# A change to a kernel

A Trainium2 kernel in raw Bass. Each change is traced through the code before it is run; then its result is given, and at the end why.

## The inputs

From the reference program:

~~~python
kernel_name = 'mk_conv_preact_d1_conv_nchw512_a931c7'
_drawn_inputs = setup_inputs
def setup_inputs(seed: int = 0):
    np.random.seed(seed)
    _w = jnp.asarray
    def _rec_inputs():
        import jax
        import jax.numpy as jnp
        _gk = jax.random.key(seed)
        x = -7.109e-05 + 0.9999 * jax.random.normal(jax.random.fold_in(_gk, 1), (8, 512, 128, 128), jnp.float32)
        return x
    x = _rec_inputs()
    def _L0_conv_setup():
        import jax, jax.numpy as jnp
        import numpy as np
        GROUPS = 32
        C = 512
        CG = C // GROUPS
        B, H, W = (8, 128, 128)
        EPS = 1e-05
        def _gn(x, w, b):
            m = jnp.mean(x, axis=(2, 3), keepdims=True)
            v = jnp.mean((x - m) ** 2, axis=(2, 3), keepdims=True)
            xn = (x - m) * jax.lax.rsqrt(v + EPS)
            return xn * w[None, :, None, None] + b[None, :, None, None]
        def _conv1x1(x, w, b):
            return jnp.einsum('nchw,oc->nohw', x, w) + b[None, :, None, None]
        key = jax.random.key(seed)
        ks = jax.random.split(key, 12)
        s = lambda k, shape: jax.random.normal(k, shape, dtype=jnp.float32) * 0.05
        return {'x': jax.random.normal(ks[0], (B, C, H, W), dtype=jnp.float32), 'w_cc': s(ks[1], (CG, 2 * CG)), 'b_cc': s(ks[2], (CG,)), 'gn1_w': jnp.ones((CG,), jnp.float32), 'gn1_b': jnp.zeros((CG,), jnp.float32), 'w_s1': s(ks[3], (CG, CG)), 'b_s1': s(ks[4], (CG,)), 'w_ph': s(ks[5], (CG, CG)), 'b_ph': s(ks[6], (CG,)), 'w_pw': s(ks[7], (CG, CG)), 'b_pw': s(ks[8], (CG,)), 'w_s3': s(ks[9], (CG, CG, 3, 3)), 'b_s3': s(ks[10], (CG,)), 'gn2_w': jnp.ones((CG,), jnp.float32), 'gn2_b': jnp.zeros((CG,), jnp.float32)}
    _L0_conv_all = _L0_conv_setup()
    _L0_conv_in = {k: v for k, v in _L0_conv_all.items() if k in ('w_cc', 'b_cc', 'gn1_w', 'gn1_b', 'w_s1', 'b_s1', 'w_ph', 'b_ph', 'w_pw', 'b_pw', 'w_s3', 'b_s3', 'gn2_w', 'gn2_b', )}
    del _L0_conv_all
    return {
        "x": x,
        "L0_conv_w_cc": _L0_conv_in["w_cc"],
        "L0_conv_b_cc": _L0_conv_in["b_cc"],
        "L0_conv_gn1_w": _L0_conv_in["gn1_w"],
        "L0_conv_gn1_b": _L0_conv_in["gn1_b"],
        "L0_conv_w_s1": _L0_conv_in["w_s1"],
        "L0_conv_b_s1": _L0_conv_in["b_s1"],
        "L0_conv_w_ph": _L0_conv_in["w_ph"],
        "L0_conv_b_ph": _L0_conv_in["b_ph"],
        "L0_conv_w_pw": _L0_conv_in["w_pw"],
        "L0_conv_b_pw": _L0_conv_in["b_pw"],
        "L0_conv_w_s3": _L0_conv_in["w_s3"],
        "L0_conv_b_s3": _L0_conv_in["b_s3"],
        "L0_conv_gn2_w": _L0_conv_in["gn2_w"],
        "L0_conv_gn2_b": _L0_conv_in["gn2_b"],
    }
def setup_inputs(seed=0):
    import zlib
    import numpy as np
    out = dict(_drawn_inputs(seed))
    spreads = {'L0_conv_gn1_w': (1.0, 0.2),
     'L0_conv_gn1_b': (0.0, 0.8),
     'L0_conv_gn2_w': (1.0, 0.6),
     'L0_conv_gn2_b': (0.0, 0.8)}
    factors = {'L0_conv_w_s1': 22.983,
     'L0_conv_b_s1': 8.0,
     'L0_conv_w_ph': 8.0,
     'L0_conv_b_ph': 8.0,
     'L0_conv_w_pw': 8.0,
     'L0_conv_b_pw': 8.0,
     'L0_conv_b_s3': 64.0}
    for name, (base, spread) in spreads.items():
        noise = np.random.default_rng([zlib.crc32(name.encode()), seed]).standard_normal(out[name].shape)
        drawn = base * np.exp(spread * noise) if base else spread * noise
        out[name] = jnp.asarray(drawn.astype(out[name].dtype))
    for name, factor in factors.items():
        out[name] = (out[name] * factor).astype(out[name].dtype)
    return out
~~~

## The kernel

This version passes the check below. Parts that the changes do not touch are left out, as marked.

~~~python
from contextlib import ExitStack
import concourse.bass as bass
from concourse import mybir
F32 = mybir.dt.float32
BF16 = mybir.dt.bfloat16
ALU = mybir.AluOpType
ACT = mybir.ActivationFunctionType
AX_X = mybir.AxisListType.X
P = 128
N, C, HT, W = 8, 512, 128, 128
CG = 16
RB = P // CG
NB = HT // RB
GROUPS = N * C // CG
PIX = HT * W
WP = W + 2
UNITS = GROUPS // 2
XS = 4
EPS = 1e-5
KW = 3
HALO = 2 * CG * KW
HALF = 2
BB = 4
RUN = (NB - 2) * WP + W
W_LOADS = 6
PER = 4
def conv_attention(nc, x, by_channel, wconv, same_channel, row_masks, halo_mask, out):
    x_g = x.rearrange("n (g c) (b r) w -> (n g) r c b w", c=CG, r=RB)
    out_g = out.rearrange("n (g c) (b r) w -> (n g) r c b w", c=CG, r=RB)
    with ExitStack() as ctx:
        def sb(name, shape, dt=F32):
            return ctx.enter_context(nc.sbuf_tensor(name, shape, dt))
        def psum(name, shape):
            return ctx.enter_context(nc.psum_tensor(name, shape, F32))
        def sem(name):
            return ctx.enter_context(nc.semaphore(name))
        xt = sb("xt", [P, XS, 2, NB, W])
        gated = sb("gated", [P, 2, 2, NB, WP])
        halo = sb("halo", [HALO, 2, 2, NB * WP])
        sp_buf = sb("sp_buf", [P, 4, NB, W])
        junk = sb("junk", [P, 3, NB * W], BF16)
        weights = sb("weights", [P, by_channel.shape[1]])
        whalo_in = sb("whalo_in", [HALO, CG])
        masks = sb("masks", [P, 3, RB])
        hmask = sb("hmask", [HALO, RB])
        mask_pix = sb("mask_pix", [P, RB])
        W_conv = sb("W_conv", [P, KW, P])
        w_part = sb("w_part", [P, 2, KW, P])
        W_halo = sb("W_halo", [HALO, P])
        W_s1h = sb("W_s1h", [P, P])
        W_s1w = sb("W_s1w", [P, P])
        W_rows = sb("W_rows", [P, P])
# ... lines 53 to 59 left out
        M_chan = sb("M_chan", [P, P])
        S_chan = sb("S_chan", [P, P])
        sums = sb("sums", [P, 2, 2, NB])
# ... lines 63 to 73 left out
        negm = sb("negm", [P, 4, 2])
# ... lines 75 to 81 left out
        cgate = sb("cgate", [P, 2, 2])
        kfac = sb("kfac", [P, 4, 2])
        consts = sb("consts", [P, 8])
        ssum2 = sb("ssum2", [P, 4, 2])
        share2 = sb("share2", [P, 4, 2])
        negm2 = sb("negm2", [P, 4])
        ssq2 = sb("ssq2", [P, 4])
        var2_e = sb("var2_e", [P, 4])
        rstd2 = sb("rstd2", [P, 4])
        scale2 = sb("scale2", [P, 4])
        bias2 = sb("bias2", [P, 4])
        conv_ps = psum("conv_ps", [P, 2, HALF * BB, W])
        norm_ps = psum("norm_ps", [P, 512])
        pos_ps = psum("pos_ps", [P, 512])
        gn2_ps = psum("gn2_ps", [P, 512])
        cw_ps = psum("cw_ps", [P, 512])
        w_in = sem("w_in")
        w_dve = sem("w_dve")
        w_pe = sem("w_pe")
        w_pool = sem("w_pool")
        x_in = [[sem(f"x_in{s}{j}") for j in range(2)] for s in range(XS)]
        halo_in = [[sem(f"halo_in{s}{j}") for j in range(2)] for s in range(2)]
        stored = [sem(f"stored{s}") for s in range(4)]
        sums_done = sem("sums_done")
        tot_done = sem("tot_done")
# ... lines 107 to 120 left out
        mod_done = sem("mod_done")
        conv_mm = sem("conv_mm")
        evac = sem("evac")
        mean2_mm = sem("mean2_mm")
        maxima_mm = sem("maxima_mm")
        negm2_done = sem("negm2_done")
        sq2_done = sem("sq2_done")
# ... lines 128 to 138 left out
        cgn = sem("cgn")
        cgate_done = sem("cgate_done")
        kfac_done = sem("kfac_done")
        def later(n, first):
            return not isinstance(n, int) or n >= first
        def real(u):
            return not isinstance(u, int) or 0 <= u < UNITS
        def turns(eng, body):
            first, last = 1, (UNITS - 4) // PER
            for t in range(-3, first * PER):
                body(t, t % PER)
            with eng.Fori(first, last) as turn:
                for q in range(PER):
                    body(turn * PER + q, q)
            for t in range(last * PER, UNITS + 1):
                body(t, t % PER)
# ... lines 155 to 160 left out
        wconv_rep = wconv_rep.rearrange("p (kw kh o) -> p kw kh o", kw=KW, kh=3)
        V = {n: vec[:, i:i + 1] for i, n in enumerate(_VECS)}
        MAXIMA = slice(2, 2 + 2 * RB)
        VAR2 = slice(2, 3)
        block = ctx.enter_context(nc.Block())
        @block.sync
        def _(sp):
            sp.dma_start(weights[:].rearrange("p k -> p () k"), by_channel.rearrange("c k -> c () k").to_broadcast(
                [CG, RB, by_channel.shape[1]])).then_inc(w_in, 16)
            hv = wconv.rearrange("c (kw kh o) -> (c kw) kh o", kw=KW, kh=3)
            sp.dma_start(whalo_in[0:HALO // 2, :], hv[:, 0, :]).then_inc(w_in, 16)
            sp.dma_start(whalo_in[HALO // 2:HALO, :], hv[:, 2, :]).then_inc(w_in, 16)
            sp.dma_start(S_chan[:, :], same_channel).then_inc(w_in, 16)
            sp.dma_start(masks[:], row_masks).then_inc(w_in, 16)
            sp.dma_start(hmask[:, :], halo_mask).then_inc(w_in, 16)
            def body(t, q):
                u, s = t - 1, (q - 1) % XS
                v, vs = t + 3, (q + 3) % XS
                h, hs = t + 1, (q + 1) % 2
                def group(rows, n):
                    size = CG * PIX
                    at = n * size if isinstance(n, int) else sp.snap(n * size)
                    first = rows[0, 0]
                    return [bass.AP(tensor=first.tensor, offset=at + r * W, ap=[list(d) for d in first.ap])
                            for r in range(RB)]
                def load(j):
                    if real(v):
                        come = group(x_g, 2 * v + j)
                        if later(v, XS):
                            sp.wait_ge(final, 2 * (v - XS) + j + 1)
                        for r in range(RB):
                            sp.dma_start(xt[r:P:RB, vs, j], come[r]).then_inc(x_in[vs][j], 16)
                def store(j):
                    if real(u):
                        g = 2 * (s % 2) + j
                        to = group(out_g, 2 * u + j)
                        sp.wait_ge(final, 2 * u + j + 1)
                        for r in range(RB):
                            sp.dma_start(to[r], sp_buf[r:P:RB, g]).then_inc(stored[g], 16)
                def halo_rows(j):
                    if real(h):
                        flat = gated[:, hs, j].rearrange("p b w -> p (b w)")
                        sp.wait_ge(mod_done, 2 * h + j + 1)
                        for side in range(2):
                            row = RB - 1 if side == 0 else 0
                            src = flat[row:P:RB, 0:NB * WP]
                            at = 0 if side == 0 else WP
                            shifts = bass.AP(tensor=src.tensor, offset=src.offset + at,
                                             ap=[list(src.ap[0]), [1, KW], [1, RUN]])
                            to = WP if side == 0 else 0
                            sp.dma_start(halo[side * CG * KW:(side + 1) * CG * KW, hs, j, to:to + RUN],
                                         shifts).then_inc(halo_in[hs][j], 16)
                load(0)
                store(0)
                halo_rows(0)
                halo_rows(1)
                load(1)
                store(1)
            turns(sp, body)
            for g in range(4):
                sp.wait_ge(stored[g], 16 * RB * (GROUPS // 4))
        @block.gpsimd
        def _(pool):
            nc.gpsimd.memset(M_all[:, :], 1.0 / (CG * PIX)).then_inc(w_pool, 1)
            for i, value in enumerate((-0.5, 1.0 / (NB * W), 1.0, EPS)):
                nc.gpsimd.memset(consts[:, 2 * i:2 * i + 2], value).then_inc(w_pool, 1)
            nc.gpsimd.memset(halo[:], 0.0).then_inc(w_pool, 1)
            pool.wait_ge(w_pool, 6)
            pool.wait_ge(w_in, 16 * W_LOADS)
            def rstd2_power(u, s, j):
                g = 2 * (s % 2) + j
# ... lines 232 to 269 left out
            def gate_products(u, s, j):
                d = s % 2
                if j == 0:
                    pool.wait_ge(ghr_done, u + 1)
                    pool.wait_ge(gates_done, 4 * u + 4)
                    if later(u, 2):
                        pool.wait_ge(conv_mm, 4 * (u - 2) + 4)
                nc.gpsimd.tensor_tensor(gated[:, d, j, :, 1:1 + W],
                                        gate_w[:, d, j].unsqueeze(1).to_broadcast([P, NB, W]),
                                        gate_hr[:, d, j].unsqueeze(2).to_broadcast([P, NB, W]),
                                        ALU.mult).then_inc(gp_done, 1)
# ... lines 281 to 307 left out
        @block.scalar
        def _(act):
            act.wait_ge(w_in, 16 * W_LOADS)
            act.wait_ge(w_pool, 6)
            def evacuate(u, s, h):
                j, k = h // 2, h % 2
                g = 2 * (s % 2) + j
                act.wait_ge(conv_mm, 4 * u + h + 1)
                if k == 0:
                    if later(u, 2):
                        act.wait_ge(stored[g], 8 * RB * (u - s % 2))
                nc.scalar.activation(sp_buf[:, g, k * 8:k * 8 + 8], conv_ps[:, h % 2], ACT.Identity,
                                     bias=V["b_s3"], accum_out=ssum2[:, g, k:k + 1]).then_inc(evac, 1)
            def square2(u, s, j):
                g = 2 * (s % 2) + j
                n = 2 * u + j
                if j == 0:
                    act.wait_ge(mean2_mm, 2 * u + 1)
                else:
                    act.wait_ge(mean2_mm, 2 * u + 2)
                if later(n, 4):
                    act.wait_ge(sig2, n - 3)
                nc.scalar.activation(share2[:, g], gn2_ps[:, 0:2], ACT.Copy, scale=-1.0,
                                     accum_out=negm2[:, g:g + 1]).then_inc(negm2_done, 1)
                act.wait_ge(negm2_done, n + 1)
                act.wait_ge(evac, 2 * n + 2)
                if later(n, 1):
                    act.wait_ge(sq2_done, n)
                nc.scalar.activation(junk[:, 2], sp_buf[:, g].rearrange("p b w -> p (b w)"), ACT.Square,
                                     bias=negm2[:, g:g + 1], accum_out=ssq2[:, g:g + 1]).then_inc(sq2_done, 1)
            def variance2(u, s, j):
                g = 2 * (s % 2) + j
                n = 2 * u + j
                act.wait_ge(var2_mm, n + 1)
                if later(n, 4):
                    act.wait_ge(rstd2_done, n - 3)
                nc.scalar.activation(var2_e[:, g:g + 1], gn2_ps[:, VAR2], ACT.Identity,
                                     bias=consts[:, 6:7]).then_inc(var2_done, 1)
            def spatial_gate(u, s, j):
                g = 2 * (s % 2) + j
                n = 2 * u + j
                act.wait_ge(rstd2_done, n + 1)
                if later(n, 4):
                    act.wait_ge(sig2, n - 3)
                nc.scalar.activation(scale2[:, g:g + 1], rstd2[:, g:g + 1], ACT.Copy,
                                     scale=V["gn2_w"]).then_inc(aff2, 1)
                act.wait_ge(aff2, 2 * n + 1)
                nc.scalar.activation(bias2[:, g:g + 1], negm2[:, g:g + 1], ACT.Identity,
                                     scale=scale2[:, g:g + 1], bias=V["gn2_b"]).then_inc(aff2, 1)
                act.wait_ge(aff2, 2 * n + 2)
                act.wait_ge(sq2_done, n + 1)
                flat = sp_buf[:, g].rearrange("p b w -> p (b w)")
                nc.scalar.activation(flat, flat, ACT.Sigmoid, scale=scale2[:, g:g + 1],
                                     bias=bias2[:, g:g + 1]).then_inc(sig2, 1)
            def body(t, q):
                a, sa = t + 1, (q + 1) % XS
                da = sa % 2
                b, sb_ = t - 1, (q - 1) % XS
                if real(b):
                    evacuate(b, sb_, 3)
                if real(a):
                    act.wait_ge(mean_mm, a + 1)
                    if later(a, 4):
# ... lines 371 to 377 left out
                        nc.scalar.activation(junk[:, j], xt[:, sa, j].rearrange("p b w -> p (b w)"), ACT.Square,
                                             bias=negm[:, sa, j:j + 1],
                                             accum_out=ssq[:, da, j:j + 1]).then_inc(sq_done, 1)
                if real(b):
                    square2(b, sb_, 1)
                if real(t):
                    evacuate(t, q, 0)
                if real(a):
                    pos = pos_ps[:, 0:2 * (NB + W)].rearrange("p (j n) -> p j n", j=2)
                    act.wait_ge(pos_mm, a + 1)
# ... lines 388 to 393 left out
                    for j in range(2):
                        nc.scalar.activation(gate_w[:, da, j], pos[:, j, NB:NB + W], ACT.Sigmoid,
                                             scale=rstd[:, sa, j:j + 1], bias=b_pos[:, 1:2]).then_inc(gates_done, 1)
                if real(b):
                    variance2(b, sb_, 1)
                if real(t):
                    evacuate(t, q, 1)
                if real(b):
                    spatial_gate(b, sb_, 1)
                if real(t):
                    square2(t, q, 0)
                if real(t):
                    evacuate(t, q, 2)
                    variance2(t, q, 0)
                    spatial_gate(t, q, 0)
                if real(a):
                    act.wait_ge(cgn, 9 * a + 9)
                    if later(a, 2):
                        act.wait_ge(kfac_done, a - 1)
# ... lines 413 to 415 left out
        def _(dve):
            made = [0]
            def link(ins):
                made[0] += 1
                ins.then_inc(w_dve, 1)
                dve.wait_ge(w_dve, made[0])
            dve.wait_ge(w_in, 16 * W_LOADS)
            def expand(dst, rep, mask, parts=P):
                link(nc.vector.tensor_tensor(dst.rearrange("p (o r) -> p o r", r=RB),
                                             rep.unsqueeze(2).to_broadcast([parts, CG, RB]),
                                             mask.unsqueeze(1).to_broadcast([parts, CG, RB]), ALU.mult))
            for kw in range(KW):
                expand(W_conv[:, kw], wconv_rep[:, kw, 1], masks[:, 1])
                for i, kh in enumerate((0, 2)):
                    expand(w_part[:, i, kw], wconv_rep[:, kw, kh], masks[:, kh])
                    link(nc.vector.tensor_tensor(W_conv[:, kw], W_conv[:, kw], w_part[:, i, kw], ALU.add))
            expand(W_halo[:, :], whalo_in[:, :], hmask[:, :], HALO)
            expand(W_s1h[:, :], ws1_rep[:, :], masks[:, 1])
            expand(W_ph[:, :], wph_rep[:, :], masks[:, 1])
            expand(W_pw[:, :], wpw_rep[:, :], masks[:, 1])
            expand(W_gmp[:, :], wcc_rep[:, 1], masks[:, 1])
            for dst, rep in ((W_s1w, ws1_rep[:, :]), (W_gap, wcc_rep[:, 0])):
                link(nc.vector.tensor_scalar(dst[:, :].rearrange("p (o r) -> p o r", r=RB),
                                             rep.unsqueeze(2).to_broadcast([P, CG, RB]), 1.0 / RB, None, ALU.mult))
            link(nc.vector.tensor_scalar(M_chan[:, :], S_chan[:, :], 1.0 / PIX, None, ALU.mult))
            link(nc.vector.tensor_scalar(mask_pix[:, :], masks[:, 1], float(PIX), None, ALU.mult))
            dve.wait_ge(w_pe, 1)
            link(nc.vector.tensor_copy(W_rows_m[:, :], pos_ps[:, 0:P]))
            link(nc.vector.tensor_copy(W_cols_m[:, :], pos_ps[:, P:2 * P]))
            link(nc.vector.tensor_scalar(W_rows[:, :], pos_ps[:, 0:P], 1.0 / W, None, ALU.mult))
            link(nc.vector.tensor_scalar(W_cols[:, :], pos_ps[:, P:2 * P], 1.0 / NB, None, ALU.mult))
            link(nc.vector.tensor_tensor(b_pos[:, :], pos_ps[:, 2 * P:2 * P + 2], vec[:, 4:6], ALU.add))
            for s in range(2):
                for col in (0, WP - 1):
                    link(nc.vector.memset(gated[:, s, :, :, col:col + 1], 0.0))
            def finish(u, s, j):
                g = 2 * (s % 2) + j
                n = 2 * u + j
# ... lines 454 to 460 left out
            def body(t, q):
# ... lines 462 to 487 left out
                def modulate(j):
                    if real(a):
                        dve.wait_ge(gp_done, 2 * a + j + 1)
                        nc.vector.scalar_tensor_tensor(gated[:, da, j, :, 1:1 + W], xt[:, sa, j],
                                                       negm[:, sa, j:j + 1], gated[:, da, j, :, 1:1 + W],
                                                       ALU.add, ALU.mult).then_inc(mod_done, 1)
                row_sums(0)
                if real(a):
# ... lines 496 to 540 left out
            turns(dve, body)
        @block.tensor
        def _(pe):
            pe.wait_ge(w_dve, 24)
            nc.tensor.matmul(pos_ps[:, 0:P], W_s1h[:, :], W_ph[:, :], start=True, stop=True)
            nc.tensor.matmul(pos_ps[:, P:2 * P], W_s1w[:, :], W_pw[:, :], start=True, stop=True)
            nc.tensor.matmul(pos_ps[:, 2 * P:2 * P + 1], W_ph[:, :], V["b_s1"], start=True, stop=True)
            nc.tensor.matmul(pos_ps[:, 2 * P + 1:2 * P + 2], W_pw[:, :], V["b_s1"], start=True,
                             stop=True).then_inc(w_pe, 1)
            pe.wait_ge(w_dve, 29)
            pe.wait_ge(w_pool, 6)
            pos = pos_ps[:, 0:2 * (NB + W)].rearrange("p (j n) -> p j n", j=2)
            def mm(ps, lhsT, rhs, start=True, stop=True):
                return nc.tensor.matmul(ps, lhsT, rhs, start=start, stop=stop)
            def body(t, q):
# ... lines 556 to 558 left out
                def mean():
                    if real(a):
                        pe.wait_ge(tot_done, a + 1)
                        if later(a, 1):
                            pe.wait_ge(var_done, a)
                        mm(norm_ps[:, 0:2], M_all[:, :], tot[:, da]).then_inc(mean_mm, 1)
                def maxima():
                    if real(a):
                        pe.wait_ge(mxx_done, a + 1)
                        if later(a, 1):
                            pe.wait_ge(ch_done, a)
                        mm(cw_ps[:, MAXIMA], M_chan[:, :], maxima_in[:, da]).then_inc(maxima_mm, 1)
                def mean2(u, s, j):
                    if real(u):
                        n = 2 * u + j
                        pe.wait_ge(evac, 2 * n + 2)
                        if later(n, 1):
                            pe.wait_ge(var2_done, n)
                        mm(gn2_ps[:, 0:2], M_chan[:, :], ssum2[:, 2 * (s % 2) + j]).then_inc(mean2_mm, 1)
                def var2(u, s, j):
                    if real(u):
                        g = 2 * (s % 2) + j
                        n = 2 * u + j
                        pe.wait_ge(sq2_done, n + 1)
                        pe.wait_ge(negm2_done, n + 1)
                        mm(gn2_ps[:, VAR2], M_chan[:, :], ssq2[:, g:g + 1]).then_inc(var2_mm, 1)
                def variance():
                    if real(a):
                        pe.wait_ge(sq_done, 2 * a + 2)
                        pe.wait_ge(negm_done, a + 1)
                        mm(norm_ps[:, 2:4], M_all[:, :], ssq[:, da]).then_inc(var_mm, 1)
                def positions():
                    if real(a):
                        pe.wait_ge(sums_done, 2 * a + 2)
                        pe.wait_ge(fold4_done, 2 * a + 2)
                        pe.wait_ge(negm_done, a + 1)
                        if later(a, 1):
                            pe.wait_ge(gates_done, 4 * a)
                        shift = negm[:, sa].unsqueeze(2)
                        mm(pos[:, :, 0:NB], W_rows[:, :], sums[:, da], stop=False)
                        mm(pos[:, :, 0:NB], W_rows_m[:, :], shift.to_broadcast([P, 2, NB]), start=False)
                        for i in range(4):
                            mm(pos[:, :, NB:NB + W], W_cols[:, :], fold4[:, da, :, i], start=i == 0, stop=False)
                        mm(pos[:, :, NB:NB + W], W_cols_m[:, :], shift.to_broadcast([P, 2, W]),
                           start=False).then_inc(pos_mm, 1)
                def channel():
                    if real(a):
                        pe.wait_ge(cin, 3 * a + 3)
                        pe.wait_ge(gmx_done, a + 1)
                        mm(cw_ps[:, 0:2], W_gap[:, :], gap_n[:, da], stop=False)
                        mm(cw_ps[:, 0:2], W_gmp[:, :], gmx_n[:, da], start=False).then_inc(ch_mm, 1)
                def conv(h, first, last):
                    if not real(t):
                        return
                    j, k = h // 2, h % 2
                    d = q % 2
                    if first == 0:
                        pe.wait_ge(mod_done, 2 * t + j + 1)
                        if later(4 * t + h, 2):
                            pe.wait_ge(evac, 4 * t + h - 1)
                    for i in range(first, last):
                        w, bank = i // 2, i % 2
                        band = (2 * k + bank) * BB
                        o = conv_ps[:, h % 2, bank * BB:(bank + 1) * BB]
                        if w < KW:
                            mm(o, W_conv[:, w], gated[:, d, j, band:band + BB, w:w + W],
                               start=w == 0, stop=False)
                        else:
                            if bank == 0:
                                pe.wait_ge(halo_in[d][j], 16 * (t - d) + 32)
                            rows = halo[:, d, j].rearrange("p (b w) -> p b w", w=WP)
                            ins = mm(o, W_halo[:, :], rows[:, band:band + BB, 0:W], start=False)
                    if last == 8:
                        ins.then_inc(conv_mm, 1)
                mean()
                conv(0, 0, 2)
                maxima()
                conv(0, 2, 4)
                mean2(b, sb_, 1)
                conv(0, 4, 7)
                variance()
                conv(0, 7, 8)
                positions()
                conv(1, 0, 1)
                var2(b, sb_, 1)
                conv(1, 1, 7)
                channel()
                conv(1, 7, 8)
                conv(2, 0, 3)
                mean2(t, q, 0)
                conv(2, 3, 8)
                conv(3, 0, 4)
                var2(t, q, 0)
                conv(3, 4, 8)
            turns(pe, body)
_VECS = ["b_cc", "gn1_w", "gn1_b", "b_s1", "b_ph", "b_pw", "b_s3", "gn2_w", "gn2_b"]
def kernel(**inputs):
    import numpy as np
    import concourse.bacc as bacc
    from concourse.bass_utils import run_bass_kernel_spmd
    def get(name):
        return np.asarray(inputs["L0_conv_" + name])
    r = np.arange(P) % RB
    o = np.arange(RB)
    same_channel = (np.arange(P)[:, None] // RB == np.arange(P)[None, :] // RB).astype(np.float32)
    row_masks = np.stack([o[None, :] == (r[:, None] + 1 - kh) for kh in range(3)], 1).astype(np.float32)
    halo_mask = np.zeros((HALO, RB), np.float32)
    halo_mask[:HALO // 2, 0] = 1
    halo_mask[HALO // 2:, RB - 1] = 1
    wconv = get("w_s3").transpose(1, 3, 2, 0).reshape(CG, KW * 3 * CG)
    arrays = {
        "x": np.asarray(inputs["x"]),
        "by_channel": np.concatenate([get("w_cc").reshape(CG, 2, CG).transpose(2, 1, 0).reshape(CG, 2 * CG),
                                      wconv, get("w_s1"), get("w_ph").T, get("w_pw").T,
                                      np.stack([get(n) for n in _VECS], 1)], 1),
        "wconv": wconv,
        "same_channel": same_channel,
        "row_masks": row_masks.reshape(P, 3 * RB),
        "halo_mask": halo_mask,
    }
    arrays = {f"in_{n}": np.ascontiguousarray(a) for n, a in arrays.items()}
    nc = bacc.Bacc("TRN2", target_bir_lowering=False, num_devices=1)
    t = {n[3:]: nc.dram_tensor(n, a.shape, mybir.dt.from_np(a.dtype), kind="ExternalInput").ap()
         for n, a in arrays.items()}
    out = nc.dram_tensor("out_0", (N, C, HT, W), F32, kind="ExternalOutput").ap()
    conv_attention(nc, t["x"], t["by_channel"], t["wconv"],
                   t["same_channel"], t["row_masks"], t["halo_mask"], out)
    res = run_bass_kernel_spmd(nc, [arrays], core_ids=[0])
    return res.results[0]["out_0"]
~~~

## The check

Each version is built for the chip and then run in the instruction-level simulator with its race detector on. The run must end, and the outputs must be finite and agree with the reference within bounds. A version can fail by a data race, a semaphore race, a deadlock, NaN or inf, wrong values, a read of memory that it has not written, or a refusal by the build. The simulator fills memory that was never written with NaN and refuses most reads of bytes that still belong to an earlier tile.

## Change 1, to the kernel above

~~~diff
--- before.py
+++ after.py
@@ -18,13 +18,14 @@
 XS = 4
 EPS = 1e-5
 KW = 3
-HALO = 2 * CG * KW
-HALF = 2
 BB = 4
-RUN = (NB - 2) * WP + W
-W_LOADS = 6
+BANKS = NB // BB
+PAIRS = RB // 2
+QUAD = 2 * CG
+ROW_TILE = P // 2
+W_LOADS = 3
 PER = 4
-def conv_attention(nc, x, by_channel, wconv, same_channel, row_masks, halo_mask, out):
+def conv_attention(nc, x, by_channel, same_channel, row_masks, out):
     x_g = x.rearrange("n (g c) (b r) w -> (n g) r c b w", c=CG, r=RB)
     out_g = out.rearrange("n (g c) (b r) w -> (n g) r c b w", c=CG, r=RB)
     with ExitStack() as ctx:
@@ -35,18 +36,14 @@
         def sem(name):
             return ctx.enter_context(nc.semaphore(name))
         xt = sb("xt", [P, XS, 2, NB, W])
-        gated = sb("gated", [P, 2, 2, NB, WP])
-        halo = sb("halo", [HALO, 2, 2, NB * WP])
+        gated = sb("gated", [P, 2, 2, NB + 2, WP])
         sp_buf = sb("sp_buf", [P, 4, NB, W])
         junk = sb("junk", [P, 3, NB * W], BF16)
         weights = sb("weights", [P, by_channel.shape[1]])
-        whalo_in = sb("whalo_in", [HALO, CG])
         masks = sb("masks", [P, 3, RB])
-        hmask = sb("hmask", [HALO, RB])
         mask_pix = sb("mask_pix", [P, RB])
         W_conv = sb("W_conv", [P, KW, P])
         w_part = sb("w_part", [P, 2, KW, P])
-        W_halo = sb("W_halo", [HALO, P])
         W_s1h = sb("W_s1h", [P, P])
         W_s1w = sb("W_s1w", [P, P])
         W_rows = sb("W_rows", [P, P])
@@ -82,15 +79,15 @@
         cgate = sb("cgate", [P, 2, 2])
         kfac = sb("kfac", [P, 4, 2])
         consts = sb("consts", [P, 8])
-        ssum2 = sb("ssum2", [P, 4, 2])
-        share2 = sb("share2", [P, 4, 2])
+        ssum2 = sb("ssum2", [P, 4, BANKS])
+        share2 = sb("share2", [P, 4, BANKS])
         negm2 = sb("negm2", [P, 4])
         ssq2 = sb("ssq2", [P, 4])
         var2_e = sb("var2_e", [P, 4])
         rstd2 = sb("rstd2", [P, 4])
         scale2 = sb("scale2", [P, 4])
         bias2 = sb("bias2", [P, 4])
-        conv_ps = psum("conv_ps", [P, 2, HALF * BB, W])
+        conv_ps = psum("conv_ps", [P, BANKS, BB, W])
         norm_ps = psum("norm_ps", [P, 512])
         pos_ps = psum("pos_ps", [P, 512])
         gn2_ps = psum("gn2_ps", [P, 512])
@@ -100,7 +97,6 @@
         w_pe = sem("w_pe")
         w_pool = sem("w_pool")
         x_in = [[sem(f"x_in{s}{j}") for j in range(2)] for s in range(XS)]
-        halo_in = [[sem(f"halo_in{s}{j}") for j in range(2)] for s in range(2)]
         stored = [sem(f"stored{s}") for s in range(4)]
         sums_done = sem("sums_done")
         tot_done = sem("tot_done")
@@ -139,6 +135,9 @@
         cgn = sem("cgn")
         cgate_done = sem("cgate_done")
         kfac_done = sem("kfac_done")
+        def row_partitions(r):
+            at = QUAD * (r // 2) + r % 2
+            return slice(at, QUAD * (r // 2 + 1), 2)
         def later(n, first):
             return not isinstance(n, int) or n >= first
         def real(u):
@@ -161,22 +160,16 @@
         wconv_rep = wconv_rep.rearrange("p (kw kh o) -> p kw kh o", kw=KW, kh=3)
         V = {n: vec[:, i:i + 1] for i, n in enumerate(_VECS)}
         MAXIMA = slice(2, 2 + 2 * RB)
-        VAR2 = slice(2, 3)
+        VAR2 = slice(BANKS, BANKS + 1)
         block = ctx.enter_context(nc.Block())
         @block.sync
         def _(sp):
-            sp.dma_start(weights[:].rearrange("p k -> p () k"), by_channel.rearrange("c k -> c () k").to_broadcast(
-                [CG, RB, by_channel.shape[1]])).then_inc(w_in, 16)
-            hv = wconv.rearrange("c (kw kh o) -> (c kw) kh o", kw=KW, kh=3)
-            sp.dma_start(whalo_in[0:HALO // 2, :], hv[:, 0, :]).then_inc(w_in, 16)
-            sp.dma_start(whalo_in[HALO // 2:HALO, :], hv[:, 2, :]).then_inc(w_in, 16)
+            sp.dma_start(weights[:, :], by_channel).then_inc(w_in, 16)
             sp.dma_start(S_chan[:, :], same_channel).then_inc(w_in, 16)
             sp.dma_start(masks[:], row_masks).then_inc(w_in, 16)
-            sp.dma_start(hmask[:, :], halo_mask).then_inc(w_in, 16)
             def body(t, q):
                 u, s = t - 1, (q - 1) % XS
                 v, vs = t + 3, (q + 3) % XS
-                h, hs = t + 1, (q + 1) % 2
                 def group(rows, n):
                     size = CG * PIX
                     at = n * size if isinstance(n, int) else sp.snap(n * size)
@@ -189,31 +182,16 @@
                         if later(v, XS):
                             sp.wait_ge(final, 2 * (v - XS) + j + 1)
                         for r in range(RB):
-                            sp.dma_start(xt[r:P:RB, vs, j], come[r]).then_inc(x_in[vs][j], 16)
+                            sp.dma_start(xt[row_partitions(r), vs, j], come[r]).then_inc(x_in[vs][j], 16)
                 def store(j):
                     if real(u):
                         g = 2 * (s % 2) + j
                         to = group(out_g, 2 * u + j)
                         sp.wait_ge(final, 2 * u + j + 1)
                         for r in range(RB):
-                            sp.dma_start(to[r], sp_buf[r:P:RB, g]).then_inc(stored[g], 16)
-                def halo_rows(j):
-                    if real(h):
-                        flat = gated[:, hs, j].rearrange("p b w -> p (b w)")
-                        sp.wait_ge(mod_done, 2 * h + j + 1)
-                        for side in range(2):
-                            row = RB - 1 if side == 0 else 0
-                            src = flat[row:P:RB, 0:NB * WP]
-                            at = 0 if side == 0 else WP
-                            shifts = bass.AP(tensor=src.tensor, offset=src.offset + at,
-                                             ap=[list(src.ap[0]), [1, KW], [1, RUN]])
-                            to = WP if side == 0 else 0
-                            sp.dma_start(halo[side * CG * KW:(side + 1) * CG * KW, hs, j, to:to + RUN],
-                                         shifts).then_inc(halo_in[hs][j], 16)
+                            sp.dma_start(to[r], sp_buf[row_partitions(r), g]).then_inc(stored[g], 16)
                 load(0)
                 store(0)
-                halo_rows(0)
-                halo_rows(1)
                 load(1)
                 store(1)
             turns(sp, body)
@@ -224,8 +202,7 @@
             nc.gpsimd.memset(M_all[:, :], 1.0 / (CG * PIX)).then_inc(w_pool, 1)
             for i, value in enumerate((-0.5, 1.0 / (NB * W), 1.0, EPS)):
                 nc.gpsimd.memset(consts[:, 2 * i:2 * i + 2], value).then_inc(w_pool, 1)
-            nc.gpsimd.memset(halo[:], 0.0).then_inc(w_pool, 1)
-            pool.wait_ge(w_pool, 6)
+            pool.wait_ge(w_pool, 5)
             pool.wait_ge(w_in, 16 * W_LOADS)
             def rstd2_power(u, s, j):
                 g = 2 * (s % 2) + j
@@ -273,8 +250,8 @@
                     pool.wait_ge(ghr_done, u + 1)
                     pool.wait_ge(gates_done, 4 * u + 4)
                     if later(u, 2):
-                        pool.wait_ge(conv_mm, 4 * (u - 2) + 4)
-                nc.gpsimd.tensor_tensor(gated[:, d, j, :, 1:1 + W],
+                        pool.wait_ge(conv_mm, 8 * (u - 2) + 8)
+                nc.gpsimd.tensor_tensor(gated[:, d, j, 1:1 + NB, 1:1 + W],
                                         gate_w[:, d, j].unsqueeze(1).to_broadcast([P, NB, W]),
                                         gate_hr[:, d, j].unsqueeze(2).to_broadcast([P, NB, W]),
                                         ALU.mult).then_inc(gp_done, 1)
@@ -308,15 +285,15 @@
         @block.scalar
         def _(act):
             act.wait_ge(w_in, 16 * W_LOADS)
-            act.wait_ge(w_pool, 6)
-            def evacuate(u, s, h):
-                j, k = h // 2, h % 2
+            act.wait_ge(w_pool, 5)
+            def evacuate(u, s, n):
+                j, k = n // BANKS, n % BANKS
                 g = 2 * (s % 2) + j
-                act.wait_ge(conv_mm, 4 * u + h + 1)
+                act.wait_ge(conv_mm, 8 * u + n + 1)
                 if k == 0:
                     if later(u, 2):
                         act.wait_ge(stored[g], 8 * RB * (u - s % 2))
-                nc.scalar.activation(sp_buf[:, g, k * 8:k * 8 + 8], conv_ps[:, h % 2], ACT.Identity,
+                nc.scalar.activation(sp_buf[:, g, k * BB:(k + 1) * BB], conv_ps[:, k], ACT.Identity,
                                      bias=V["b_s3"], accum_out=ssum2[:, g, k:k + 1]).then_inc(evac, 1)
             def square2(u, s, j):
                 g = 2 * (s % 2) + j
@@ -327,10 +304,10 @@
                     act.wait_ge(mean2_mm, 2 * u + 2)
                 if later(n, 4):
                     act.wait_ge(sig2, n - 3)
-                nc.scalar.activation(share2[:, g], gn2_ps[:, 0:2], ACT.Copy, scale=-1.0,
+                nc.scalar.activation(share2[:, g], gn2_ps[:, 0:BANKS], ACT.Copy, scale=-1.0,
                                      accum_out=negm2[:, g:g + 1]).then_inc(negm2_done, 1)
                 act.wait_ge(negm2_done, n + 1)
-                act.wait_ge(evac, 2 * n + 2)
+                act.wait_ge(evac, BANKS * (n + 1))
                 if later(n, 1):
                     act.wait_ge(sq2_done, n)
                 nc.scalar.activation(junk[:, 2], sp_buf[:, g].rearrange("p b w -> p (b w)"), ACT.Square,
@@ -364,7 +341,7 @@
                 da = sa % 2
                 b, sb_ = t - 1, (q - 1) % XS
                 if real(b):
-                    evacuate(b, sb_, 3)
+                    evacuate(b, sb_, 7)
                 if real(a):
                     act.wait_ge(mean_mm, a + 1)
                     if later(a, 4):
@@ -378,10 +355,11 @@
                         nc.scalar.activation(junk[:, j], xt[:, sa, j].rearrange("p b w -> p (b w)"), ACT.Square,
                                              bias=negm[:, sa, j:j + 1],
                                              accum_out=ssq[:, da, j:j + 1]).then_inc(sq_done, 1)
+                if real(t):
+                    evacuate(t, q, 0)
+                    evacuate(t, q, 1)
                 if real(b):
                     square2(b, sb_, 1)
-                if real(t):
-                    evacuate(t, q, 0)
                 if real(a):
                     pos = pos_ps[:, 0:2 * (NB + W)].rearrange("p (j n) -> p j n", j=2)
                     act.wait_ge(pos_mm, a + 1)
@@ -394,18 +372,21 @@
                     for j in range(2):
                         nc.scalar.activation(gate_w[:, da, j], pos[:, j, NB:NB + W], ACT.Sigmoid,
                                              scale=rstd[:, sa, j:j + 1], bias=b_pos[:, 1:2]).then_inc(gates_done, 1)
+                if real(t):
+                    evacuate(t, q, 2)
                 if real(b):
                     variance2(b, sb_, 1)
                 if real(t):
-                    evacuate(t, q, 1)
+                    evacuate(t, q, 3)
                 if real(b):
                     spatial_gate(b, sb_, 1)
                 if real(t):
+                    evacuate(t, q, 4)
                     square2(t, q, 0)
-                if real(t):
-                    evacuate(t, q, 2)
+                    evacuate(t, q, 5)
                     variance2(t, q, 0)
                     spatial_gate(t, q, 0)
+                    evacuate(t, q, 6)
                 if real(a):
                     act.wait_ge(cgn, 9 * a + 9)
                     if later(a, 2):
@@ -420,23 +401,27 @@
                 ins.then_inc(w_dve, 1)
                 dve.wait_ge(w_dve, made[0])
             dve.wait_ge(w_in, 16 * W_LOADS)
-            def expand(dst, rep, mask, parts=P):
-                link(nc.vector.tensor_tensor(dst.rearrange("p (o r) -> p o r", r=RB),
-                                             rep.unsqueeze(2).to_broadcast([parts, CG, RB]),
-                                             mask.unsqueeze(1).to_broadcast([parts, CG, RB]), ALU.mult))
+            def expand(dst, rep, mask):
+                by_row = mask.rearrange("p (q t) -> p q t", t=2)
+                for pair in range(PAIRS):
+                    link(nc.vector.tensor_tensor(
+                        dst[:, QUAD * pair:QUAD * (pair + 1)].rearrange("p (o t) -> p o t", t=2),
+                        rep.unsqueeze(2).to_broadcast([P, CG, 2]),
+                        by_row[:, pair].unsqueeze(1).to_broadcast([P, CG, 2]), ALU.mult))
             for kw in range(KW):
                 expand(W_conv[:, kw], wconv_rep[:, kw, 1], masks[:, 1])
                 for i, kh in enumerate((0, 2)):
                     expand(w_part[:, i, kw], wconv_rep[:, kw, kh], masks[:, kh])
                     link(nc.vector.tensor_tensor(W_conv[:, kw], W_conv[:, kw], w_part[:, i, kw], ALU.add))
-            expand(W_halo[:, :], whalo_in[:, :], hmask[:, :], HALO)
             expand(W_s1h[:, :], ws1_rep[:, :], masks[:, 1])
             expand(W_ph[:, :], wph_rep[:, :], masks[:, 1])
             expand(W_pw[:, :], wpw_rep[:, :], masks[:, 1])
             expand(W_gmp[:, :], wcc_rep[:, 1], masks[:, 1])
             for dst, rep in ((W_s1w, ws1_rep[:, :]), (W_gap, wcc_rep[:, 0])):
-                link(nc.vector.tensor_scalar(dst[:, :].rearrange("p (o r) -> p o r", r=RB),
-                                             rep.unsqueeze(2).to_broadcast([P, CG, RB]), 1.0 / RB, None, ALU.mult))
+                for pair in range(PAIRS):
+                    link(nc.vector.tensor_scalar(
+                        dst[:, QUAD * pair:QUAD * (pair + 1)].rearrange("p (o t) -> p o t", t=2),
+                        rep.unsqueeze(2).to_broadcast([P, CG, 2]), 1.0 / RB, None, ALU.mult))
             link(nc.vector.tensor_scalar(M_chan[:, :], S_chan[:, :], 1.0 / PIX, None, ALU.mult))
             link(nc.vector.tensor_scalar(mask_pix[:, :], masks[:, 1], float(PIX), None, ALU.mult))
             dve.wait_ge(w_pe, 1)
@@ -445,9 +430,7 @@
             link(nc.vector.tensor_scalar(W_rows[:, :], pos_ps[:, 0:P], 1.0 / W, None, ALU.mult))
             link(nc.vector.tensor_scalar(W_cols[:, :], pos_ps[:, P:2 * P], 1.0 / NB, None, ALU.mult))
             link(nc.vector.tensor_tensor(b_pos[:, :], pos_ps[:, 2 * P:2 * P + 2], vec[:, 4:6], ALU.add))
-            for s in range(2):
-                for col in (0, WP - 1):
-                    link(nc.vector.memset(gated[:, s, :, :, col:col + 1], 0.0))
+            link(nc.vector.memset(gated[:].rearrange("p s j b w -> p (s j b w)"), 0.0))
             def finish(u, s, j):
                 g = 2 * (s % 2) + j
                 n = 2 * u + j
@@ -488,8 +471,8 @@
                 def modulate(j):
                     if real(a):
                         dve.wait_ge(gp_done, 2 * a + j + 1)
-                        nc.vector.scalar_tensor_tensor(gated[:, da, j, :, 1:1 + W], xt[:, sa, j],
-                                                       negm[:, sa, j:j + 1], gated[:, da, j, :, 1:1 + W],
+                        nc.vector.scalar_tensor_tensor(gated[:, da, j, 1:1 + NB, 1:1 + W], xt[:, sa, j],
+                                                       negm[:, sa, j:j + 1], gated[:, da, j, 1:1 + NB, 1:1 + W],
                                                        ALU.add, ALU.mult).then_inc(mod_done, 1)
                 row_sums(0)
                 if real(a):
@@ -541,14 +524,14 @@
             turns(dve, body)
         @block.tensor
         def _(pe):
-            pe.wait_ge(w_dve, 24)
+            pe.wait_ge(w_dve, 68)
             nc.tensor.matmul(pos_ps[:, 0:P], W_s1h[:, :], W_ph[:, :], start=True, stop=True)
             nc.tensor.matmul(pos_ps[:, P:2 * P], W_s1w[:, :], W_pw[:, :], start=True, stop=True)
             nc.tensor.matmul(pos_ps[:, 2 * P:2 * P + 1], W_ph[:, :], V["b_s1"], start=True, stop=True)
             nc.tensor.matmul(pos_ps[:, 2 * P + 1:2 * P + 2], W_pw[:, :], V["b_s1"], start=True,
                              stop=True).then_inc(w_pe, 1)
-            pe.wait_ge(w_dve, 29)
-            pe.wait_ge(w_pool, 6)
+            pe.wait_ge(w_dve, 74)
+            pe.wait_ge(w_pool, 5)
             pos = pos_ps[:, 0:2 * (NB + W)].rearrange("p (j n) -> p j n", j=2)
             def mm(ps, lhsT, rhs, start=True, stop=True):
                 return nc.tensor.matmul(ps, lhsT, rhs, start=start, stop=stop)
@@ -571,10 +554,10 @@
                 def mean2(u, s, j):
                     if real(u):
                         n = 2 * u + j
-                        pe.wait_ge(evac, 2 * n + 2)
+                        pe.wait_ge(evac, BANKS * (n + 1))
                         if later(n, 1):
                             pe.wait_ge(var2_done, n)
-                        mm(gn2_ps[:, 0:2], M_chan[:, :], ssum2[:, 2 * (s % 2) + j]).then_inc(mean2_mm, 1)
+                        mm(gn2_ps[:, 0:BANKS], M_chan[:, :], ssum2[:, 2 * (s % 2) + j]).then_inc(mean2_mm, 1)
                 def var2(u, s, j):
                     if real(u):
                         g = 2 * (s % 2) + j
@@ -607,49 +590,54 @@
                         pe.wait_ge(gmx_done, a + 1)
                         mm(cw_ps[:, 0:2], W_gap[:, :], gap_n[:, da], stop=False)
                         mm(cw_ps[:, 0:2], W_gmp[:, :], gmx_n[:, da], start=False).then_inc(ch_mm, 1)
-                def conv(h, first, last):
-                    if not real(t):
-                        return
-                    j, k = h // 2, h % 2
-                    d = q % 2
-                    if first == 0:
-                        pe.wait_ge(mod_done, 2 * t + j + 1)
-                        if later(4 * t + h, 2):
-                            pe.wait_ge(evac, 4 * t + h - 1)
-                    for i in range(first, last):
-                        w, bank = i // 2, i % 2
-                        band = (2 * k + bank) * BB
-                        o = conv_ps[:, h % 2, bank * BB:(bank + 1) * BB]
-                        if w < KW:
-                            mm(o, W_conv[:, w], gated[:, d, j, band:band + BB, w:w + W],
-                               start=w == 0, stop=False)
-                        else:
-                            if bank == 0:
-                                pe.wait_ge(halo_in[d][j], 16 * (t - d) + 32)
-                            rows = halo[:, d, j].rearrange("p (b w) -> p b w", w=WP)
-                            ins = mm(o, W_halo[:, :], rows[:, band:band + BB, 0:W], start=False)
-                    if last == 8:
+                def tiles(u, d, n, half, kw, start):
+                    j, k = n // BANKS, n % BANKS
+                    for o in range(PAIRS):
+                        band = 1 + BB * k
+                        if half == 1 and o == 0:
+                            band -= 1
+                        if half == 0 and o == PAIRS - 1:
+                            band += 1
+                        rows = slice(ROW_TILE * half, ROW_TILE * (half + 1))
+                        cols = slice(QUAD * o, QUAD * (o + 1))
+                        ins = mm(conv_ps[cols, k], W_conv[rows, kw, cols],
+                                 gated[rows, d, j, band:band + BB, kw:kw + W], start=start and kw == 0,
+                                 stop=not start and kw == KW - 1)
+                    return ins
+                def slot(n, first=0, last=KW):
+                    if real(t) and first == 0:
+                        if n % BANKS == 0:
+                            pe.wait_ge(mod_done, 2 * t + n // BANKS + 1)
+                        if later(8 * t + n, BANKS):
+                            pe.wait_ge(evac, 8 * t + n - BANKS + 1)
+                    for kw in range(first, last):
+                        if real(t):
+                            tiles(t, q % 2, n, 0, kw, True)
+                        if n > 0:
+                            if real(t):
+                                ins = tiles(t, q % 2, n - 1, 1, kw, False)
+                        elif real(b):
+                            ins = tiles(b, sb_ % 2, 7, 1, kw, False)
+                    if last == KW and (real(t) if n > 0 else real(b)):
                         ins.then_inc(conv_mm, 1)
                 mean()
-                conv(0, 0, 2)
                 maxima()
-                conv(0, 2, 4)
+                slot(0)
+                slot(1)
                 mean2(b, sb_, 1)
-                conv(0, 4, 7)
+                positions()
+                slot(2)
+                slot(3, 0, 1)
                 variance()
-                conv(0, 7, 8)
-                positions()
-                conv(1, 0, 1)
+                channel()
+                slot(3, 1, KW)
+                slot(4)
                 var2(b, sb_, 1)
-                conv(1, 1, 7)
-                channel()
-                conv(1, 7, 8)
-                conv(2, 0, 3)
+                slot(5)
                 mean2(t, q, 0)
-                conv(2, 3, 8)
-                conv(3, 0, 4)
+                slot(6)
+                slot(7)
                 var2(t, q, 0)
-                conv(3, 4, 8)
             turns(pe, body)
 _VECS = ["b_cc", "gn1_w", "gn1_b", "b_s1", "b_ph", "b_pw", "b_s3", "gn2_w", "gn2_b"]
 def kernel(**inputs):
@@ -658,30 +646,25 @@
     from concourse.bass_utils import run_bass_kernel_spmd
     def get(name):
         return np.asarray(inputs["L0_conv_" + name])
-    r = np.arange(P) % RB
+    p = np.arange(P)
+    c, r = p % QUAD // 2, 2 * (p // QUAD) + p % 2
     o = np.arange(RB)
-    same_channel = (np.arange(P)[:, None] // RB == np.arange(P)[None, :] // RB).astype(np.float32)
-    row_masks = np.stack([o[None, :] == (r[:, None] + 1 - kh) for kh in range(3)], 1).astype(np.float32)
-    halo_mask = np.zeros((HALO, RB), np.float32)
-    halo_mask[:HALO // 2, 0] = 1
-    halo_mask[HALO // 2:, RB - 1] = 1
+    same_channel = (c[:, None] == c[None, :]).astype(np.float32)
+    row_masks = np.stack([o[None, :] == (r[:, None] + 1 - kh) % RB for kh in range(3)], 1).astype(np.float32)
     wconv = get("w_s3").transpose(1, 3, 2, 0).reshape(CG, KW * 3 * CG)
     arrays = {
         "x": np.asarray(inputs["x"]),
         "by_channel": np.concatenate([get("w_cc").reshape(CG, 2, CG).transpose(2, 1, 0).reshape(CG, 2 * CG),
                                       wconv, get("w_s1"), get("w_ph").T, get("w_pw").T,
-                                      np.stack([get(n) for n in _VECS], 1)], 1),
-        "wconv": wconv,
+                                      np.stack([get(n) for n in _VECS], 1)], 1)[c],
         "same_channel": same_channel,
         "row_masks": row_masks.reshape(P, 3 * RB),
-        "halo_mask": halo_mask,
     }
     arrays = {f"in_{n}": np.ascontiguousarray(a) for n, a in arrays.items()}
     nc = bacc.Bacc("TRN2", target_bir_lowering=False, num_devices=1)
     t = {n[3:]: nc.dram_tensor(n, a.shape, mybir.dt.from_np(a.dtype), kind="ExternalInput").ap()
          for n, a in arrays.items()}
     out = nc.dram_tensor("out_0", (N, C, HT, W), F32, kind="ExternalOutput").ap()
-    conv_attention(nc, t["x"], t["by_channel"], t["wconv"],
-                   t["same_channel"], t["row_masks"], t["halo_mask"], out)
+    conv_attention(nc, t["x"], t["by_channel"], t["same_channel"], t["row_masks"], out)
     res = run_bass_kernel_spmd(nc, [arrays], core_ids=[0])
     return res.results[0]["out_0"]
~~~

### Trace

1. Hunks in order.
- Constants: `BANKS` = 4, `PAIRS` = 4, `QUAD` = 32, `ROW_TILE` = 64, `W_LOADS` = 3; `HALO`, `HALF`, `RUN` go.
- `gated` becomes [P,2,2,18,130]; the halo buffers go.
- `ssum2`, `share2` widen to 4 columns; `conv_ps` becomes [P,4,4,128].
- `halo_in` goes; `row_partitions` is added.
- `VAR2` becomes column 4; three weight DMAs; loads and stores use the new partitions; `halo_rows` goes.
- Pool: `w_pool` 5, `conv_mm` wait 8(u−2)+8, `gated` bands 1..16.
- ACT: eight evacuations per unit, new order, `evac` wait 4(n+1).
- DVE: `expand` per pair, one memset of all `gated`, `modulate` bands 1..16.
- PE: `w_dve` 68 and 74, `mean2`, `tiles`/`slot`, new order.
- Host: new `c`, `r`, wrapped masks, `by_channel[c]`.

2. Layout and space. `row_partitions(3)` is slice(33, 64, 2): 16 partitions with r = 2·1+1 = 3 and c = 0..15, matching the host formula. Each `conv_ps[:, k]` is 512 fp32, one bank; 4 + 4 other tensors make 8 banks. `gated` grows by 2·2·2·130·4 = 4,160 bytes per partition and `halo` frees 33,280, so SBUF shrinks.

3. Setup counts. Pool increments `w_pool` 1 + 4 = 5; SP issues three DMAs, 48 = 16·3. DVE links: per kw 4 + 2·(4+1) = 14, so 42; four expands give 58; two scalar loops give 66; `M_chan`, `mask_pix` give 68. Five PSUM reads give 73 and the memset is 74. PE waits 68 and 74, so the zero borders of `gated` precede every conv read. Pool's first write of `gated` follows `gates_done`, which follows `pos_mm`, which PE issues after the wait for 74.

4. Is the wrapped band right? The mask puts input row r onto output row (r+1−kh) mod 8. Output row 0 takes r = 7 (half 1) from the previous band: `half == 1 and o == 0` gives band−1. From rows 4..7 only r = 7 reaches output rows 0 and 1, so the shift harms nothing else. Output row 7 takes r = 0 from band+1, likewise alone among rows 0..3 for output rows 6 and 7. Indices run 0..16+1 = 17, inside 18 bands. Half 0 has `start` at kw 0 per quadrant; half 1 accumulates a slot later. The arithmetic holds.

5. `conv_mm` and `evac` counts. `slot(n)` increments for tile n−1; `slot(0)` does so for tile 7 of b. At t = 0, slot(0) does not increment and slots 1..7 give 1..7; slot(0) of t = 1 gives 8. Tile n of unit u is therefore 8u+n+1, as `evacuate` waits. Bank reuse: slot(n) waits `evac` ≥ 8t+n−3, the evacuation of tile n−4 in the same bank. At t = 128 only the half of tile 7 of unit 127 runs, giving 1024.

6. Do PE and ACT still interleave without a cycle? In the passing code PE runs `variance()` before `positions()`. The new order is mean, maxima, slot 0, slot 1, mean2, `positions()`, slot 2, slot(3,0,1), `variance()`. The printed ACT gate for unit a is
`nc.scalar.activation(gate_w[:, da, j], pos[...], ACT.Sigmoid, scale=rstd[:, sa, j:j + 1], ...)`
and it precedes `evacuate(t, q, 2)`. `rstd` for unit a needs the variance of unit a: the printed `variance()` forms it in `norm_ps[:, 2:4]` from `ssq`. The lines that turn it into `rstd` and the wait for it are left out. So the question is whether PE can reach `variance()` with only what ACT has done before its gates.

7. Run at t = 5, a = 6. Before the gates ACT does evacuate(4,7), the squares, evacuate(5,0), evacuate(5,1): `evac` reaches 42, needing `conv_mm` ≥ 42, which slot(2) gives. slot(2) waits `evac` ≥ 39 and slot(3) waits `evac` ≥ 40, tile 7 of unit 4, met early. `positions()` waits `negm_done` and `gates_done` ≥ 24, from the earlier part of this trip and the previous trip. `variance()` waits `sq_done` ≥ 14, done before evacuate(5,0). PE reaches `variance()` without the gates. That suspicion closes.

8. The next instruction is new in this place: `channel()` now directly follows `variance()` and precedes `slot(3, 1, KW)` and `var2(b, sb_, 1)`. It waits `cin` ≥ 3a+3 and `gmx_done` ≥ a+1, whose producers are left out. In the passing code it came after `var2(b,1)` and after `positions()`, and before `conv(1,7,8)`. ACT there ran gates, `variance2(b,1)`, then evacuate(t,1), which needed `channel()` passed, so `channel()` never depended on ACT work after `variance2(b,1)`. Now it also precedes `var2(b,1)`, so a dependence on `variance2(b,1)` would close a cycle. Such a dependence can only run through the unprinted Pool or DVE order, for example a Pool that runs `rstd2_power(b,1)` ahead of the channel inputs. The printed lines show no such edge, and the place stays open.

9. Rest of the trip, t = 5. ACT after gates: evacuate(5,2) needs `conv_mm` 43, the end of slot(3,1,3). `variance2(4,1)` needs `var2_mm`, after slot(4); slot(4) waits `evac` ≥ 41, met. evacuate(5,3) needs 44, from slot(4). `spatial_gate(4,1)` needs `rstd2_done`. evacuate(5,4) needs 45 from slot(5), which waits `evac` ≥ 42. `mean2(5,0)` waits `evac` ≥ 44 and `var2_done` ≥ 10, both met by then. slot(6) waits 43, slot(7) waits 44. `var2(5,0)` waits `sq2_done` 11 from `square2(5,0)`. evacuate(5,5) needs slot(6), evacuate(5,6) slot(7). No printed cycle.

10. Do two row tiles meet in one bank? The Trainium skill, "PSUM — Partial Sum Buffer", states that different row tiles may not access one bank at the same time and that software must synchronise them. Within a slot, half 0 writes bank n%4 and half 1 bank (n−1)%4. Across slots: in slot(n), kw = 2, rows 0..63 write bank n%4 in four matmuls; four matmuls of rows 64..127 write bank (n−1)%4; slot(n+1) issues four of rows 0..63 into bank (n+1)%4; then rows 64..127 write bank n%4. The waits in slot(n+1) are `evac` ≥ 8t+n−2 and `mod_done`. That `evac` value implies `conv_mm` for tile n−3, raised in slot(n−2), so it covers no matmul of slot(n). No semaphore lies between the half-0 writes and the half-1 writes of the same bank and quadrant.

11. Does queue order close it? The Trainium skill, "TensorE: Matmul & The Clock Gate", states that matmuls start and end in program order but that tiles run concurrently with starts a few nanoseconds apart. A later start is therefore not a start after the earlier end. Eight intervening matmuls make overlap unlikely in time, since they reuse the same row tiles, yet no page states that as an order. In the passing code every conv matmul started at row 0. The pair `conv_ps[cols, k]` from rows 0..63 and rows 64..127 is unordered, first at t = 0: slot(0) into bank 0, then slot(1) half 1 into bank 0.

12. Other hazards. `gate_products` waits `conv_mm` ≥ 8(u−2)+8, the last read of that `gated` slot. `gn2_ps` column 4 is written by `var2` after `negm2_done`, and `mean2` waits `var2_done`, so the bank has one user at a time. All four `ssum2` columns are written before `evac` reaches 4(n+1). Output tiles start at partitions 0/32/64/96 and operands at 0/64, as tile positions require.

13. Weighing. Counts, indices, values and space close. The possible cycle at `channel()` rests on unprinted lines and is not shown. The unsynchronised writes of two row tiles into one bank stand in the printed code on every trip, from t = 0. The forecast is a PSUM bank conflict reported as a data race; a pass remains possible if the intervening matmuls count as order, and a deadlock at `channel()` is the lesser risk.

Verdict before the run: it fails with a data race (chance of passing: 36 in 100).

### Result

The version failed with a data race.

~~~text
PsumBankConflict: PSUM bank conflict (core 0): PE WRITE(conv_ps) and the earlier PE WRITE(conv_ps) both use PSUM bank 0, partitions 0-31, and nothing orders them: the earlier instruction is PE instruction #27 and engine PE is only synchronized with PE instructions through #16. PSUM collision: two Tensor Engine matmuls from different row tiles (stationary operands at SBUF partitions 0 and 64, tiling mode 64x32) write the same PSUM bank quadrant (partitions 0-31 and 0-31) without ordering. The PE array runs different row tiles of one tiling mode concurrently; on trn2 this is NRT error 1004 (PSUM_COLLISION) at 4 or more fp32 columns per matmul and silently wrong sums at 1-2 columns.
Prior Instruction I-3842 :  PE Matmult out=[dt.float32@conv_ps_set:[[2048, 32], [1, 512]]] in=[dt.float32@gated_set+132:[[9360, 64], [130, 4], [1, 128]], dt.float32@W_conv_set+256:[[384, 64], [1, 32]]] start_tensor_calc=False stop_tensor_calc=False tile_size=(64, 32) tile_position=(0, 0) 
Current Instruction I-3850 :  PE Matmult out=[dt.float32@conv_ps_set:[[2048, 32], [1, 512]]] in=[dt.float32@gated_set+599040:[[9360, 64], [130, 4], [1, 128]], dt.float32@W_conv_set+24576:[[384, 64], [1, 32]]] start_tensor_calc=False stop_tensor_calc=False tile_size=(64, 32) tile_position=(64, 0) 
~~~

## Trying a fix

Steps 10 and 11 found it: `conv_ps` bank 0, partitions 0-31, row tiles at 0 and 64, where PE #27 is unordered because PE is synchronised only through #16. Each tile's last half-0 matmul must raise a semaphore that PE awaits before that tile's half 1, including tile 7's in the next `slot(0)`.

~~~diff
--- before.py
+++ after.py
@@ -117,4 +117,5 @@
         mod_done = sem("mod_done")
         conv_mm = sem("conv_mm")
+        half_mm = sem("half_mm")
         evac = sem("evac")
         mean2_mm = sem("mean2_mm")
@@ -613,5 +614,9 @@
                     for kw in range(first, last):
                         if real(t):
-                            tiles(t, q % 2, n, 0, kw, True)
+                            ins = tiles(t, q % 2, n, 0, kw, True)
+                            if kw == KW - 1:
+                                ins.then_inc(half_mm, 1)
+                        if kw == 0 and (real(t) if n > 0 else real(b)):
+                            pe.wait_ge(half_mm, 8 * t + n)
                         if n > 0:
                             if real(t):
~~~

Before half 1 of tile n-1, `half_mm` has exactly 8t+n increments, all issued earlier by PE; the next comes later in program order. At t = 128 only `slot(0)` waits, for 1024, so the new wait closes no cycle. Bank reuse is ordered by `evac`. One semaphore replaces the four removed `halo_in`. The remaining risk is a fault hidden so far, above all the `channel()` order against left-out lines, so a pass is likely but not certain. Chance of passing: 83 in 100.

The patched version passed the check.

The run confirms the order by `half_mm` in the simulator; the patched version was not run on a chip. The patch cures the fault: half 1 of a tile now starts only after all twelve half-0 matmuls of that tile are complete. It keeps the row tiles of the change. The one wait in `slot` serves all tiles, tile 7 included, and the printed code shows no other place to mend.

## Why change 1 failed

Step 10 gives the rule that the change broke. Before the change every conv matmul read operands that started at partition 0, so queue order sufficed. One increment covers the twelve half-0 matmuls of a tile, since the Trainium skill, "TensorE: Matmul & The Clock Gate", states that matmuls end in program order.

On a chip an overlap at 512 columns gives error 1004; whether this pair overlaps, seven matmuls apart, is not run.

The trace in hindsight. Steps 10 and 11 decided it; step 11 named the reported place, `slot(0)` against `slot(1)` in bank 0 at t = 0.

Step 11 is false in "Eight intervening matmuls": at t = 0 `slot(0)` has no half 1, so 3 + 4 = 7 lie between I-3842 and I-3850; most later pairs on one quadrant have 11 or more. Step 10 gives "The waits in slot(n+1)" as `evac` and `mod_done`; `slot(1)` at t = 0 has neither.

Steps 6 to 8 rested partly on left-out lines. The patched version keeps `channel()` where step 8 doubted it and ends in the simulator, so no cycle arises there. The message settles step 13's doubt: the checker does not count intervening matmuls as order.

To carry over. When a change lets matmuls of different row tiles write PSUM, list each bank and quadrant that both tiles write. Where both run in one tiling mode, check for an explicit drain between the two tiles' writes, or for a semaphore raised on the first tile's last matmul there, or on a later matmul, and waited on before the second tile's first, directly or through another engine, including the first trips where guarded waits are skipped.
